# A change to a kernel

A Trainium2 kernel in raw Bass. Each change is traced through the code before it is run; then its result is given, and at the end why.

## The inputs

From the reference program:

~~~python
kernel_name = 'mk_adaln_attn_ffn_d1_seqx_r8_ee9bc7'
~~~

The reference program's inputs, by name, type and shape:

~~~text
x: float32 [8, 128, 512]
condB_codebook: float32 [8]
itok_B_0_7: int32 [8]
L0_cond_weight: float32 [512, 512]
L0_cond_scale_log: float32 [512, 4, 1]
L0_cond_lora_A: float32 [64, 512]
L0_cond_lora_B: float32 [512, 64]
L0_attn_Wqkv: float32 [512, 384]
L0_attn_bqkv: float32 [384]
L0_attn_Wo: float32 [128, 512]
L0_attn_bo: float32 [512]
L0_cond2_W: float32 [512, 512]
L0_cond2_Wr: float32 [8, 512]
L0_cond2_A: float32 [8, 16, 512]
L0_cond2_B: float32 [8, 512, 16]
L0_ffn_qweight: int32 [512, 512]
L0_ffn_scale: float32 []
L0_ffn_zero_point: float32 []
L0_ffn_bias: float32 [512]
~~~

## The kernel

This version passes the check below. Parts that the changes do not touch are left out, as marked.

~~~python
from contextlib import ExitStack
import concourse.bass as bass
from concourse import mybir
F32 = mybir.dt.float32
F32R = mybir.dt.float32r
I32 = mybir.dt.int32
U32 = mybir.dt.uint32
ALU = mybir.AluOpType
ACT = mybir.ActivationFunctionType
AX = mybir.AxisListType
P = 128
def block_kernel(nc, small_in, lora_in, hl_t, x_t, cond_w, q_t, moe_w, wo_t, exp_b, wqkv, ffn_bias, lang, out):
    BATCH, SEQ, C = out.shape
    CT = C // P
    HALVES = 2
    TPH = BATCH // HALVES
    HT = TPH * SEQ
    PAIRS = BATCH // 2
    PT = 2 * SEQ
    D = wo_t.shape[2]
    RANK = P // 2
    E, R = 8, 16
    ER = E * R
    HL = hl_t.shape[2]
    LEVELS = 8
    CUTS = LEVELS - 1
    GROUPS = CT * CT
    SOFTMAX_SCALE = float(D) ** -0.5
    LORA_COPIES = 2
    LORA_SCALE = 32.0 / 64.0 / LORA_COPIES
    CUT_GAIN = 2.0 ** 40
    LANG_BIAS = 5.0
    EXPERT_SCALE = 32.0 / 16.0
    CODEBOOK_FLOOR = 1e-8
    WARM_UP = 7
    DELTA_BANKS = (0, 1, 4, 5)
    X_LOADS = ("x0", "x0", "x1", "x1", "x2", "x2", "x2", "x2")
    HL_PARTS = ((0, 1), (2, 3), (4,), (5, 6, 7))
    assert SEQ == P and D == P and ER == P and HL == ER + E and HT == 512 and C == 512
    assert x_t.shape == (PAIRS, P, CT, PT)
    with ExitStack() as ctx:
        def sb(name, shape, dt=F32):
            return ctx.enter_context(nc.sbuf_tensor(name, shape, dt))
        def sem(name):
            return ctx.enter_context(nc.semaphore(name))
        SMALL = small_in.shape[1]
        small = sb("small", [P, SMALL])
        cb, ffn_scal = small[:, 0:LEVELS], small[:, LEVELS:LEVELS + 1]
        zero_point = small[:, LEVELS + 1:LEVELS + 2]
        qkv_bias, bo_col = small[:, LEVELS + 2:LEVELS + 5], small[:, LEVELS + 5:LEVELS + 5 + CT]
        scale = small[:, SMALL - GROUPS:SMALL]
        inv_scale = sb("inv_scale", [P, GROUPS])
        ffn_bias_bc = sb("ffn_bias_bc", [P, C])
        lang_i = sb("lang_i", [P, BATCH], I32)
        cb_tmp = sb("cb_tmp", [P, 4])
        levels = sb("levels", [P, LEVELS])
        floor = sb("floor", [P, GROUPS])
        cuts = sb("cuts", [P, CUTS])
        cut_bias = sb("cut_bias", [P, CUTS])
        ident = sb("ident", [P, P])
        ident_r = sb("ident_r", [P, P], F32R)
        blank = sb("blank", [P, P])
        lora = sb("lora", [P, 2, C])
        hlT = sb("hlT", [P, CT, HL])
        xT = sb("xT", [P, PAIRS, CT, PT])
        xT_hi = sb("xT_hi", [P, CT, BATCH * SEQ], F32R)
        xT_lo = sb("xT_lo", [P, CT, BATCH * SEQ], F32R)
        cond_n = sb("cond_n", [P, CT, C])
        q_i = sb("q_i", [P, CT, C], I32)
        moe = sb("moe", [P, CT, C])
        wqkv_n = sb("wqkv_n", [P, CT, 3 * D])
        split_a_hi = sb("split_a_hi", [P, CT, C], F32R)
        split_a_lo = sb("split_a_lo", [P, CT, C], F32R)
        split_b_hi = sb("split_b_hi", [P, CT, C], F32R)
        split_b_lo = sb("split_b_lo", [P, CT, C], F32R)
        G_hi = sb("G_hi", [P, CT, C], F32R)
# ... lines 77 to 82 left out
        woT = sb("woT", [P, CT, D])
        def as_tiles(ap):
            return ap.rearrange("p (t n) -> p t n", t=CT)
# ... lines 86 to 95 left out
        woG_hi = expb_hi[:, :, :].rearrange("p t n -> p (t n)")
        woG_lo = expb_lo[:, :, :].rearrange("p t n -> p (t n)")
        woHL = sb("woHL", [D, HL])
        boG = sb("boG", [P, C])
        y_bias = ffn_bias_bc
        hl_bias = sb("hl_bias", [P, HL])
        delta = sb("delta", [P, CT, C])
        cond_work = sb("cond_work", [P, 2, CT, C])
# ... lines 104 to 107 left out
        def place(ap, n):
            return ap[:, 2 * n:2 * n + 2, :]
# ... lines 110 to 119 left out
        lang_hot = sb("lang_hot", [P, BATCH, E])
        expert_no = sb("expert_no", [P, E])
        top = sb("top", [P, BATCH, 8])
        top_at = sb("top_at", [P, BATCH, 8], U32)
        top_exp = sb("top_exp", [P, BATCH])
        weight = sb("weight", [P, BATCH])
        gate = sb("gate", [P, BATCH, E])
        gate2 = sb("gate2", [P, BATCH, E])
        y_out = cond_work[:, :, :, :].rearrange("p a t c -> p (a t) c")
        EARLY = 7
        psum = [ctx.enter_context(nc.psum_tensor(f"psum{b}", [P, 512], F32)) for b in range(8)]
        LOADS = (["small", "lora_b", "lora_a", "hlT", "x0", "x1", "x2", "woT", "exp_b", "wqkv", "ffn_bias", "lang"]
                 + [f"{n}{o}" for n in ("q", "moe") for o in range(CT)] + ["cond_w0", "cond_w1"])
        loaded = {n: sem(f"ld_{n}") for n in LOADS}
        delta_done = sem("delta_done")
        G_done = sem("G_done")
        Bf_done = sem("Bf_done")
        woG_done = sem("woG_done")
        woHL_done = sem("woHL_done")
        boG_done = sem("boG_done")
        boHL_done = sem("boHL_done")
# ... lines 141 to 158 left out
        woG_hi_ready = sem("woG_hi_ready")
# ... lines 160 to 167 left out
        w_eff_hi_ready = sem("w_eff_hi_ready")
# ... lines 169 to 177 left out
        blank_ready = sem("blank_ready")
        expert_no_ready = sem("expert_no_ready")
        dve_step = sem("dve_step")
        levels_ready = sem("levels_ready")
        floor_ready = sem("floor_ready")
        picks_ready = sem("picks_ready")
        cut_bias_ready = sem("cut_bias_ready")
        w_ready = sem("w_ready")
        w_lo_ready = sem("w_lo_ready")
        ident_r_ready = sem("ident_r_ready")
        norm_first_ready = sem("norm_first_ready")
        picked = sem("picked")
        G_lo_ready = sem("G_lo_ready")
        Bf_lo_ready = sem("Bf_lo_ready")
        woG_lo_ready = sem("woG_lo_ready")
        lang_hot_ready = sem("lang_hot_ready")
        inv_scale_ready = sem("inv_scale_ready")
        wd_ready = sem("wd_ready")
        w_eff_ready = sem("w_eff_ready")
        w_eff_late_lo_ready = sem("w_eff_late_lo_ready")
        bo_G_ready = sem("bo_G_ready")
        bo_HL_ready = sem("bo_HL_ready")
        M_lo_ready = sem("M_lo_ready")
        max_ready = sem("max_ready")
        probs_ready = sem("probs_ready")
        oT_lo_ready = sem("oT_lo_ready")
        logits_ready = sem("logits_ready")
        hl_read = sem("hl_read")
        top_diff_ready = sem("top_diff_ready")
        gh_ready = sem("gh_ready")
        ghT_lo_ready = sem("ghT_lo_ready")
        y_ready = sem("y_ready")
        pool_step = sem("pool_step")
        ident_ready = sem("ident_ready")
        ones_ready = sem("ones_ready")
        y_bias_ready = sem("y_bias_ready")
        wd_late_ready = sem("wd_late_ready")
        norm_late_ready = sem("norm_late_ready")
        w_eff_lo_ready = sem("w_eff_lo_ready")
        level_late_set = sem("level_late_set")
        moe_lo_ready = sem("moe_lo_ready")
        expb_lo_ready = sem("expb_lo_ready")
        xT_lo_ready = sem("xT_lo_ready")
        woT_lo_ready = sem("woT_lo_ready")
        wqkv_ready = sem("wqkv_ready")
        hl_x_ready = sem("hl_x_ready")
# ... lines 224 to 226 left out
        def _(sp):
            def load(name, dst, src):
                sp.dma_start(dst, src).then_inc(loaded[name], 16)
            def load_proj_weights(o):
                load(f"q{o}", q_i[:, o, :], q_t[:, o, :])
                load(f"moe{o}", moe[:, o, :], moe_w[:, o, :])
            load("lora_b", lora[:, 0, :], lora_in[:, 0, :])
            load("small", small[:, :], small_in)
            load_proj_weights(0)
            load("cond_w0", cond_n[:, 0:2, :], cond_w[:, 0:2, :])
            load("hlT", hlT[:, :, :], hl_t)
            load("x0", xT[:, 0, :, :], x_t[0])
            load_proj_weights(1)
            load_proj_weights(2)
            load("cond_w1", cond_n[:, 2:4, :], cond_w[:, 2:4, :])
            load_proj_weights(3)
            load("x1", xT[:, 1, :, :], x_t[1])
            load("woT", woT[:, :, :], wo_t)
            load("exp_b", expb[:, :, :], exp_b)
            load("wqkv", wqkv_n[:, :, :], wqkv)
            load("x2", xT[:, 2:4, :, :].rearrange("p h t n -> p h (t n)"), x_t[2:4].rearrange("h p t n -> p h (t n)"))
            load("ffn_bias", ffn_bias_bc[:, :], ffn_bias.partition_broadcast(P))
            load("lang", lang_i[:, :], lang.partition_broadcast(P))
            for b in range(BATCH):
                sp.wait_ge(y_ready, b + 1)
                sp.dma_start(out[b], y_out[:, b, :]).then_inc(stored, 16)
            sp.wait_ge(stored, 16 * BATCH)
        def by_group(ap):
            return ap.rearrange("p (g n) -> p g n", n=P)
        def floor_of(h):
            return floor[:, GROUPS // 2 * h:GROUPS // 2 * (h + 1)].unsqueeze(2).to_broadcast([P, GROUPS // 2, P])
        def x_pair(pair):
            return slice(pair * PT, (pair + 1) * PT)
        def half(ap, h):
            return ap[:, 2 * h:2 * h + 2, :].rearrange("p t n -> p (t n)")
        def blocks(h):
            return cond_n[:, 2 * h:2 * h + 2, :].rearrange("p t (g n) -> p (t g) n", n=P)
        def nth(j, h):
            return CUTS * h + j
        @block.scalar
        def _(act):
            def rounded(hi, full, ready):
                act.activation(hi, full, ACT.Copy).then_inc(ready, 1)
            act.dma_start(lora[:, 1, :], lora_in[:, 1, :]).then_inc(loaded["lora_a"], 16)
            act.wait_ge(loaded["small"], 16)
            act.activation(scale, scale, ACT.Exp).then_inc(scale_ready, 1)
            def moe_hi(o):
                act.wait_ge(loaded[f"moe{o}"], 16)
                rounded(split_a_hi[:, o, :], moe[:, o, :], moe_hi_ready)
            def w_hi(o):
                act.wait_ge(w_ready, o + 1)
                rounded(split_b_hi[:, o, :], w_ffn[:, o, :], w_hi_ready)
            def beyond_cut(j, h):
                n = nth(j, h)
                if (j, h) == (0, 0):
                    act.wait_ge(norm_first_ready, 1)
                    act.wait_ge(cut_bias_ready, 1)
                elif j == 0:
                    act.wait_ge(norm_late_ready, 1)
                if n >= len(beyond):
                    act.wait_ge(picked, n - len(beyond) + 1)
                act.activation(beyond[n % len(beyond)], half(cond_n, h), ACT.Relu, bias=cut_bias[:, j:j + 1], scale=CUT_GAIN)\
                   .then_inc(beyond_ready, 1)
            def x_hi(pair):
                act.wait_ge(loaded[X_LOADS[2 * pair]], 16)
                act.wait_ge(loaded[X_LOADS[2 * pair + 1]], 16)
                rounded(xT_hi[:, :, x_pair(pair)], xT[:, pair, :, :], xT_hi_ready)
            def hl_raw(part, bank, at=0):
                ts = HL_PARTS[part]
                act.wait_ge(xhl_done, part + 1)
                act.activation(hl[:, ts[0]:ts[-1] + 1, :],
                               psum[bank][:, at:at + len(ts) * HL].rearrange("p (t n) -> p t n", t=len(ts)),
                               ACT.Copy).then_inc(hl_raw_ready, 1)
            def delta_out(o):
                act.wait_ge(delta_done, o + 1)
                act.activation(delta[:, o, :], psum[DELTA_BANKS[o]][:, :], ACT.Copy, scale=LORA_SCALE).then_inc(delta_ready, 1)
            def w_eff_hi(o):
                act.wait_ge(w_eff_ready, o + 1)
                rounded(split_a_hi[:, o, :], level[:, o, :], w_eff_hi_ready)
            def wqkv_round(o):
                act.wait_ge(loaded["wqkv"], 16)
                rounded(wqkv_hi[:, o, :], wqkv_n[:, o, :], wqkv_hi_ready)
            delta_out(0)
# ... lines 310 to 327 left out
            beyond_cut(5, 0)
            act.wait_ge(loaded["exp_b"], 16)
            rounded(expb_hi[:, 1:CT, :], expb[:, 1:CT, :], expb_hi_ready)
            beyond_cut(6, 0)
            for i in range(CT):
                act.wait_ge(G_done, i + 1)
                rounded(G_hi[:, i, :], psum[i][:, :], G_hi_ready)
            beyond_cut(0, 1)
# ... lines 336 to 354 left out
            beyond_cut(6, 1)
            act.wait_ge(loaded["woT"], 16)
            rounded(woT_hi, woT[:, :, :], woT_hi_ready)
            w_eff_hi(2)
# ... lines 359 to 361 left out
            for i in range(CT):
                act.wait_ge(M_done, i + 1)
                act.activation(split_b_hi[:, i, 0:3 * D], psum[i][:, 0:3 * D], ACT.Copy).then_inc(M_hi_ready, 1)
            def qkv_out(h, which, bank, n):
                act.wait_ge(qkvT_done, n)
                if which == 2:
                    act.activation(vT[:, h, :], psum[bank][:, :], ACT.Copy).then_inc(qkvT_ready, 1)
                else:
                    act.activation((qT, kT)[which][:, h, :], psum[bank][:, :], ACT.Identity,
                                   bias=qkv_bias[:, which:which + 1]).then_inc(qkvT_ready, 1)
            def v_out(h, bank):
                act.wait_ge(v_done, h + 1)
                act.activation(v[:, h, :], psum[bank][:, :], ACT.Copy).then_inc(v_ready, 1)
            def exps(h, bank):
                act.wait_ge(max_ready, h + 1)
                for b in range(TPH):
                    n = TPH * h + b
                    act.activation(probs[:, h, b * P:(b + 1) * P], psum[bank][:, b * P:(b + 1) * P], ACT.Exp,
                                   bias=neg_max[:, n:n + 1], scale=SOFTMAX_SCALE,
                                   accum_out=row_sum[:, n:n + 1]).then_inc(exp_ready, 1)
            def probsT_out(h, bank):
                act.wait_ge(probsT_done, h + 1)
                act.activation(probsT[:, h, :], psum[bank][:, :], ACT.Copy).then_inc(probsT_ready, 1)
            def oT_out(h, bank):
                act.wait_ge(oT_done, h + 1)
                act.activation(oT[:, h, :], psum[bank][:, :], ACT.Identity, bias=qkv_bias[:, 2:3])\
                   .then_inc(oT_ready, 1)
                act.wait_ge(oT_ready, h + 1)
                act.activation(oT_hi[:, h, :], oT[:, h, :], ACT.Copy).then_inc(oT_hi_ready, 1)
            def top_exps(h):
                act.wait_ge(top_diff_ready, h + 1)
                act.activation(top_exp[:, TPH * h:TPH * (h + 1)], top_exp[:, TPH * h:TPH * (h + 1)], ACT.Exp)\
                   .then_inc(top_exp_ready, 1)
            def ghT_out(h, bank):
                act.wait_ge(ghT_done, h + 1)
                act.activation(ghT_hi[:, h, :], psum[bank][:, :], ACT.Copy).then_inc(ghT_hi_ready, 1)
            qkv_out(0, 0, 0, 1)
            qkv_out(0, 1, 1, 2)
            act.wait_ge(woG_done, 1)
            rounded(woG_hi, psum[3][:, :], woG_hi_ready)
            qkv_out(0, 2, 2, 3)
            act.wait_ge(boHL_done, 1)
            act.activation(hl_bias[:, :], psum[1][:, 0:HL], ACT.Copy).then_inc(hl_bias_ready, 1)
            exps(0, 3)
            qkv_out(1, 2, 0, 4)
            v_out(0, 2)
            act.wait_ge(boG_done, 1)
            act.activation(boG[:, :], psum[1][:, :], ACT.Copy).then_inc(boG_ready, 1)
            probsT_out(0, 3)
            qkv_out(1, 1, 2, 5)
# ... lines 412 to 423 left out
        def _(pool):
            steps = [0]
            def alone(ins):
                steps[0] += 1
                ins.then_inc(pool_step, 1)
                pool.wait_ge(pool_step, steps[0])
            def rest(lo, full, hi, ready):
                pool.tensor_tensor(lo, full, hi, ALU.subtract).then_inc(ready, 1)
            alone(pool.memset(ident[:, :], 0.0))
            pool.affine_select(out=ident[:, :], in_=ident[:, :], compare_op=ALU.not_equal, fill=1.0,
                               base=0, pattern=[[-1, P]], channel_multiplier=1).then_inc(ident_ready, 1)
            pool.memset(ones[:, :], 1.0).then_inc(ones_ready, 1)
            def x_lo(pair):
                pool.wait_ge(xT_hi_ready, pair + 1)
                rest(xT_lo[:, :, x_pair(pair)], xT[:, pair, :, :], xT_hi[:, :, x_pair(pair)], xT_lo_ready)
            def wqkv_rest(o):
                pool.wait_ge(wqkv_hi_ready, o + 1)
                rest(wqkv_lo[:, o, :], wqkv_n[:, o, :], wqkv_hi[:, o, :], wqkv_ready)
            def w_eff_rest(o):
                pool.wait_ge(w_eff_hi_ready, o + 1)
                rest(split_a_lo[:, o, :], level[:, o, :], split_a_hi[:, o, :], w_eff_lo_ready)
            def moe_rest(o):
                pool.wait_ge(moe_hi_ready, o)
                rest(split_a_lo[:, o, :], moe[:, o, :], split_a_hi[:, o, :], moe_lo_ready)
# ... lines 448 to 451 left out
            pool.wait_ge(w_lo_ready, 3)
            pool.wait_ge(loaded["cond_w1"], 16)
            pool.wait_ge(delta_ready, CT)
            pool.tensor_tensor(cond_n[:, 2:4, :], cond_n[:, 2:4, :], delta[:, 2:4, :], ALU.add).then_inc(wd_late_ready, 1)
            pool.wait_ge(wd_late_ready, 1)
            pool.wait_ge(inv_scale_ready, 1)
# ... lines 458 to 470 left out
            wqkv_rest(3)
            pool.wait_ge(w_eff_late_lo_ready, 2)
            pool.wait_ge(woT_hi_ready, 1)
            rest(woT_lo, woT[:, :, :], woT_hi, woT_lo_ready)
            x_lo(2)
            x_lo(3)
            def hl_x(part):
                ts = HL_PARTS[part]
                t = slice(ts[0], ts[-1] + 1)
                pool.wait_ge(hl_raw_ready, part + 1)
                pool.wait_ge(hl_bias_ready, 1)
                alone(pool.tensor_tensor(hl[:, t, :], hl[:, t, :],
                                         hl_bias[:, :].unsqueeze(1).to_broadcast([P, len(ts), HL]), ALU.add))
                pool.wait_ge(lang_hot_ready, 1)
                pool.tensor_tensor(hl[:, t, ER:HL], hl[:, t, ER:HL], lang_hot[:, t, :], ALU.add)\
                    .then_inc(hl_x_ready, 1)
            hl_x(0)
            hl_x(1)
            hl_x(2)
            pool.wait_ge(boG_ready, 1)
            pool.wait_ge(loaded["ffn_bias"], 16)
            pool.tensor_tensor(y_bias[:, :], boG[:, :], ffn_bias_bc[:, :], ALU.add).then_inc(y_bias_ready, 1)
            hl_x(3)
        @block.vector
        def _(dve):
            steps = [0]
            def mark(ins):
                steps[0] += 1
                ins.then_inc(dve_step, 1)
                return steps[0]
            def alone(ins):
                dve.wait_ge(dve_step, mark(ins))
            dve.memset(blank[:, :], 0.0).then_inc(blank_ready, 1)
            for e in range(E):
                dve.memset(expert_no[:, e:e + 1], float(e)).then_inc(expert_no_ready, 1)
            dve.wait_ge(loaded["small"], 16)
            mark(dve.tensor_reduce(cb_tmp[:, 0:1], cb, AX.X, ALU.max))
            alone(dve.tensor_reduce(cb_tmp[:, 1:2], cb, AX.X, ALU.min))
# ... lines 509 to 518 left out
            def bo_hl():
                dve.wait_ge(loaded["hlT"], 16)
                at = mark(dve.tensor_scalar(bo_HL[:, :], hlT[:, 0, :], bo_col[:, 0:1], None, ALU.mult))
                for c in range(1, CT):
                    dve.wait_ge(dve_step, at)
                    ins = dve.scalar_tensor_tensor(bo_HL[:, :], hlT[:, c, :], bo_col[:, c:c + 1], bo_HL[:, :],
                                                   ALU.mult, ALU.add)
                    if c == CT - 1:
                        ins.then_inc(bo_HL_ready, 1)
                    else:
                        at = mark(ins)
            def keep(j, op, k):
                return mark(dve.tensor_tensor(cuts[:, j:j + 1], cuts[:, j:j + 1], cuts[:, k:k + 1], op))
            def w_full(o):
                dve.wait_ge(loaded[f"q{o}"], 16)
                dve.tensor_scalar(w_ffn[:, o, :], q_i[:, o, :], zero_point, ffn_scal, ALU.subtract, ALU.mult)\
                   .then_inc(w_ready, 1)
            def w_lo(o):
                dve.wait_ge(w_hi_ready, o)
                dve.tensor_tensor(split_b_lo[:, o, :], w_ffn[:, o, :], split_b_hi[:, o, :], ALU.subtract)\
                   .then_inc(w_lo_ready, 1)
            def w_delta_first():
                dve.wait_ge(loaded["cond_w0"], 16)
                dve.wait_ge(delta_ready, 2)
                dve.tensor_tensor(cond_n[:, 0:2, :], cond_n[:, 0:2, :], delta[:, 0:2, :], ALU.add).then_inc(wd_ready, 1)
            def pick(j, h):
                n = nth(j, h)
# ... lines 546 to 557 left out
            def w_eff(o):
                dve.wait_ge(picked, nth(CUTS - 1, o // 2) + 1)
                dve.tensor_tensor(level[:, o, :], level[:, o, :], delta[:, o, :], ALU.add).then_inc(w_eff_ready, 1)
            def w_eff_lo(o):
                dve.wait_ge(w_eff_hi_ready, o + 1)
                dve.tensor_tensor(split_a_lo[:, o, :], level[:, o, :], split_a_hi[:, o, :], ALU.subtract)\
                   .then_inc(w_eff_late_lo_ready, 1)
            def G_rest(i):
                dve.wait_ge(G_hi_ready, i + 1)
                dve.tensor_tensor(G_lo[:, i, :], psum[i][:, :], G_hi[:, i, :], ALU.subtract).then_inc(G_lo_ready, 1)
            dve.wait_ge(dve_step, cuts_at)
            keep(1, ALU.min, 3)
            keep(5, ALU.max, 3)
            kept = keep(4, ALU.max, 3)
            dve.wait_ge(ident_ready, 1)
            dve.tensor_copy(ident_r[:, :], ident[:, :]).then_inc(ident_r_ready, 1)
            dve.wait_ge(dve_step, kept)
            keep(0, ALU.min, 1)
            keep(2, ALU.max, 1)
            keep(4, ALU.min, 5)
            kept = keep(6, ALU.max, 5)
            dve.wait_ge(dve_step, kept)
            alone(dve.tensor_tensor(cuts[:, 2:3], cuts[:, 2:3], cuts[:, 3:4], ALU.min))
            dve.tensor_tensor(psum[EARLY][:, 0:CUTS * GROUPS].rearrange("p (j g) -> p j g", j=CUTS),
                              levels[:, 1:LEVELS].unsqueeze(2).to_broadcast([P, CUTS, GROUPS]),
                              scale.unsqueeze(1).to_broadcast([P, CUTS, GROUPS]), ALU.mult).then_inc(picks_ready, 1)
            dve.tensor_scalar(cut_bias[:, :], cuts[:, :], -CUT_GAIN, None, ALU.mult).then_inc(cut_bias_ready, 1)
            w_full(0)
# ... lines 586 to 621 left out
            for i in range(CT):
                dve.wait_ge(M_hi_ready, i + 1)
                dve.tensor_tensor(split_b_lo[:, i, 0:3 * D], psum[i][:, 0:3 * D], split_b_hi[:, i, 0:3 * D],
                                  ALU.subtract).then_inc(M_lo_ready, 1)
            dve.wait_ge(loaded["lang"], 16)
            alone(dve.tensor_copy(lang_f[:, :], lang_i[:, :]))
            dve.wait_ge(expert_no_ready, E)
            alone(dve.tensor_tensor(lang_hot[:, :, :], lang_f[:, :].unsqueeze(2).to_broadcast([P, BATCH, E]),
                                    expert_no[:, :].unsqueeze(1).to_broadcast([P, BATCH, E]), ALU.is_equal))
            dve.tensor_scalar(lang_hot[:, :, :], lang_hot[:, :, :], LANG_BIAS, None, ALU.mult).then_inc(lang_hot_ready, 1)
            bo_hl()
            dve.wait_ge(G_lo_ready, CT)
            parts = [part[:, c, :].bitcast(F32) for c in range(CT) for part in (G_hi, G_lo)]
            one = mark(dve.tensor_scalar(bo_G[:, :], parts[0], bo_col[:, 0:1], None, ALU.mult))
            for n in range(1, 2 * CT):
                dve.wait_ge(dve_step, one)
                one = mark(dve.scalar_tensor_tensor(bo_G[:, :], parts[n], bo_col[:, n // 2:n // 2 + 1], bo_G[:, :],
                                                    ALU.mult, ALU.add))
            dve.wait_ge(ones_ready, 1)
            mark(dve.tensor_copy(ones_r[:, :], ones[:, :]))
            dve.wait_ge(dve_step, one)
            dve.tensor_copy(bo_G_hi[:, :], bo_G[:, :]).then_inc(bo_G_ready, 1)
            dve.wait_ge(bo_G_ready, 1)
            dve.tensor_tensor(bo_G_lo[:, :], bo_G[:, :], bo_G_hi[:, :], ALU.subtract).then_inc(bo_G_ready, 1)
            dve.wait_ge(woG_hi_ready, 1)
            dve.tensor_tensor(woG_lo, psum[3][:, :], woG_hi, ALU.subtract).then_inc(woG_lo_ready, 1)
            def softmax_max(h, bank):
                dve.wait_ge(scores_done, h + 1)
                m = neg_max[:, TPH * h:TPH * (h + 1)]
                alone(dve.tensor_reduce(m, psum[bank][:, :].rearrange("p (b k) -> p b k", b=TPH), AX.X, ALU.max))
                dve.tensor_scalar(m, m, -SOFTMAX_SCALE, None, ALU.mult).then_inc(max_ready, 1)
            def softmax_norm(h):
                dve.wait_ge(exp_ready, TPH * (h + 1))
                s = row_sum[:, TPH * h:TPH * (h + 1)]
                alone(dve.reciprocal(s, s))
                pr = probs[:, h, :].rearrange("p (b k) -> p b k", b=TPH)
                dve.tensor_tensor(pr, pr, s.unsqueeze(2).to_broadcast([P, TPH, P]), ALU.mult).then_inc(probs_ready, 1)
            def o_lo(h):
                dve.wait_ge(oT_hi_ready, h + 1)
                dve.tensor_tensor(oT_lo[:, h, :], oT[:, h, :], oT_hi[:, h, :], ALU.subtract).then_inc(oT_lo_ready, 1)
            def gating(h, banks):
                t0 = TPH * h
                T = slice(t0, t0 + TPH)
                def add_o(pair, cols):
                    p = hl[:, t0 + 2 * pair:t0 + 2 * pair + 2, cols]
                    o = psum[banks[pair]][:, 0:2 * HL].rearrange("p (t n) -> p t n", t=2)[:, :, cols]
                    return dve.tensor_tensor(p, o, p, ALU.add)
                for pair in range(2):
                    dve.wait_ge(hl_done, 2 * h + pair + 1)
                    dve.wait_ge(hl_x_ready, pair + 1 if h == 0 else len(HL_PARTS))
                    add_o(pair, slice(ER, HL)).then_inc(logits_ready, 1)
                for t in range(t0, t0 + TPH):
                    dve.wait_ge(logits_ready, 2 * h + (t - t0) // 2 + 1)
                    last = mark(dve.max(top[:, t, :], hl[:, t, ER:HL]))
                dve.wait_ge(dve_step, last)
                dve.tensor_tensor(top_exp[:, T], top[:, T, 1], top[:, T, 0], ALU.subtract).then_inc(top_diff_ready, 1)
                for t in range(t0, t0 + TPH):
                    last = mark(dve.max_index(top_at[:, t, :], top[:, t, :], hl[:, t, ER:HL]))
                add_o(0, slice(0, ER)).then_inc(hl_read, 1)
                dve.wait_ge(dve_step, last)
                nos = expert_no[:, :].unsqueeze(1).to_broadcast([P, TPH, E])
                def over_experts(ap):
                    return ap.unsqueeze(2).to_broadcast([P, TPH, E])
                mark(dve.tensor_tensor(gate[:, T, :], nos, over_experts(top_at[:, T, 0]), ALU.is_equal))
                hot = mark(dve.tensor_tensor(gate2[:, T, :], nos, over_experts(top_at[:, T, 1]), ALU.is_equal))
                add_o(1, slice(0, ER)).then_inc(hl_read, 1)
                dve.wait_ge(top_exp_ready, h + 1)
                dve.wait_ge(dve_step, hot)
                one = mark(dve.tensor_tensor(gate2[:, T, :], gate2[:, T, :], over_experts(top_exp[:, T]), ALU.mult))
                both = mark(dve.tensor_scalar(weight[:, T], top_exp[:, T], 1.0, None, ALU.add))
                dve.wait_ge(dve_step, one)
                mark(dve.tensor_tensor(gate[:, T, :], gate[:, T, :], gate2[:, T, :], ALU.add))
                dve.wait_ge(dve_step, both)
                alone(dve.reciprocal(weight[:, T], weight[:, T]))
                alone(dve.tensor_tensor(gate[:, T, :], gate[:, T, :], over_experts(weight[:, T]), ALU.mult))
                dve.wait_ge(hl_read, 2 * h + 2)
                dve.tensor_tensor(gh[:, h, :].rearrange("p (t e r) -> p t e r", t=TPH, e=E),
                                  hl[:, T, 0:ER].rearrange("p t (e r) -> p t e r", e=E),
                                  gate[:, T, :].unsqueeze(3).to_broadcast([P, TPH, E, R]), ALU.mult)\
                   .then_inc(gh_ready, 1)
            def gh_lo(h, bank):
                dve.wait_ge(ghT_hi_ready, h + 1)
                dve.tensor_tensor(ghT_lo[:, h, :], psum[bank][:, :], ghT_hi[:, h, :], ALU.subtract)\
                   .then_inc(ghT_lo_ready, 1)
            def y_store(t):
                dve.wait_ge(y_done, t + 1)
                dve.wait_ge(y_bias_ready, 1)
                dve.tensor_tensor(y_out[:, t, :], psum[4 + t % 4][:, :], y_bias[:, :], ALU.add).then_inc(y_ready, 1)
            softmax_max(0, 3)
            softmax_norm(0)
            o_lo(0)
            gating(0, (1, 2))
            softmax_max(1, 0)
            gh_lo(0, 1)
            softmax_norm(1)
            for t in range(TPH):
                y_store(t)
            o_lo(1)
            gating(1, (2, 3))
            gh_lo(1, 0)
            for t in range(TPH, BATCH):
                y_store(t)
        @block.tensor
        def _(pe):
            def three(out_ap, l_hi, l_lo, r_hi, r_lo, first, last):
                pe.matmul(out_ap, l_hi, r_hi, start=first, stop=False)
                pe.matmul(out_ap, l_hi, r_lo, start=False, stop=False)
                return pe.matmul(out_ap, l_lo, r_hi, start=False, stop=last)
            pe.wait_ge(blank_ready, 1)
            def idle_turns(n):
                for _ in range(n):
                    pe.matmul(psum[6][:, 0:P], blank[:, :], blank[:, :], start=True, stop=True)
            idle_turns(WARM_UP)
            pe.wait_ge(loaded["lora_b"], 16)
            pe.wait_ge(loaded["lora_a"], 16)
            for o in range(CT):
                pe.matmul(psum[DELTA_BANKS[o]][:, :], lora[:, 0, o * P:(o + 1) * P], lora[:, 1, :], start=True, stop=True)\
                  .then_inc(delta_done, 1)
            def x_hl(part, bank, batches=None, base=0):
                for t in (batches or HL_PARTS[part]):
                    pe.wait_ge(loaded[X_LOADS[t]], 16)
                    at, s = base + (t - HL_PARTS[part][0]) * HL, slice(t % 2 * SEQ, (t % 2 + 1) * SEQ)
                    for c in range(CT):
                        mm = pe.matmul(psum[bank][:, at:at + HL], xT[:, t // 2, c, s], hlT[:, c, :],
                                       start=(c == 0), stop=(c == CT - 1))
                if t == HL_PARTS[part][-1]:
                    mm.then_inc(xhl_done, 1)
            def G_first():
                pe.wait_ge(w_ready, 1)
                pe.wait_ge(loaded["moe0"], 16)
                for i in range(CT):
                    if i in DELTA_BANKS:
                        pe.wait_ge(delta_ready, i + 1)
                    pe.matmul(psum[i][:, :], moe[:, 0, i * P:(i + 1) * P], w_ffn[:, 0, :], start=True, stop=False)
            def G_product(o):
                pe.wait_ge(moe_hi_ready, o)
                pe.wait_ge(w_hi_ready, o)
                for i in range(CT):
                    pe.matmul(psum[i][:, :], split_a_hi[:, o, i * P:(i + 1) * P], split_b_hi[:, o, :],
                              start=False, stop=False)
                pe.wait_ge(w_lo_ready, o)
                for i in range(CT):
                    pe.matmul(psum[i][:, :], split_a_hi[:, o, i * P:(i + 1) * P], split_b_lo[:, o, :],
                              start=False, stop=False)
                pe.wait_ge(moe_lo_ready, o)
                for i in range(CT):
                    s = slice(i * P, (i + 1) * P)
                    pe.matmul(psum[i][:, :], split_a_lo[:, o, s], split_b_hi[:, o, :], start=False, stop=False)
                    if o == CT - 1:
                        pe.matmul(psum[i][:, s], ident_r[:, :], ident_r[:, :], start=False, stop=True)\
                          .then_inc(G_done, 1)
            G_first()
            pe.wait_ge(loaded["hlT"], 16)
            x_hl(0, 6)
            G_product(1)
            G_product(2)
            pe.wait_ge(ident_r_ready, 1)
            G_product(3)
            pe.wait_ge(delta_ready, CT)
            x_hl(1, 5)
            pe.wait_ge(loaded["woT"], 16)
            pe.wait_ge(hl_raw_ready, 1)
            for c in range(CT):
                mm = pe.matmul(psum[6][:, 0:HL], woT[:, c, :], hlT[:, c, :], start=(c == 0), stop=(c == CT - 1))
            mm.then_inc(woHL_done, 1)
            x_hl(2, 6, base=HL)
            pe.wait_ge(loaded["exp_b"], 16)
            pe.matmul(psum[4][:, :], expb[:, 0, :], w_ffn[:, 0, :], start=True, stop=False)
            pe.wait_ge(expb_lo_ready, 1)
            for o in range(1, CT):
                mm = three(psum[4][:, :], expb_hi[:, o, :], expb_lo[:, o, :], split_b_hi[:, o, :],
                           split_b_lo[:, o, :], False, o == CT - 1)
            mm.then_inc(Bf_done, 1)
            def y_x(t, channels=range(CT)):
                for c in channels:
                    s = slice(t * SEQ, (t + 1) * SEQ)
                    three(psum[4 + t % 4][:, :], xT_hi[:, c, s], xT_lo[:, c, s], G_hi[:, c, :], G_lo[:, c, :],
                          c == 0, False)
            def y_o(t):
                h, s = t // TPH, slice((t % TPH) * SEQ, (t % TPH + 1) * SEQ)
                three(psum[4 + t % 4][:, :], oT_hi[:, h, s], oT_lo[:, h, s], woG_hi, woG_lo, False, False)
            def y_gh(t):
                h, s = t // TPH, slice((t % TPH) * SEQ, (t % TPH + 1) * SEQ)
                three(psum[4 + t % 4][:, :], ghT_hi[:, h, s], ghT_lo[:, h, s], Bf_hi[:, :], Bf_lo[:, :], False, True)\
                    .then_inc(y_done, 1)
            def M_part(o, i):
                return three(psum[i][:, 0:3 * D], split_a_hi[:, o, i * P:(i + 1) * P], split_a_lo[:, o, i * P:(i + 1) * P],
                             wqkv_hi[:, o, :], wqkv_lo[:, o, :], o == 0, o == CT - 1)
            def wo_G(bank):
                pe.wait_ge(woT_lo_ready, 1)
                for c in range(CT):
                    mm = three(psum[bank][:, :], woT_hi[:, c, :], woT_lo[:, c, :], G_hi[:, c, :], G_lo[:, c, :],
                               c == 0, c == CT - 1)
                mm.then_inc(woG_done, 1)
            pe.wait_ge(G_lo_ready, CT)
            pe.wait_ge(xT_lo_ready, 1)
# ... lines 818 to 825 left out
            for o in range(2):
                pe.wait_ge(wqkv_ready, o + 1)
                pe.wait_ge(w_eff_lo_ready, o + 1)
                for i in range(CT):
                    M_part(o, i)
            pe.wait_ge(picked, HALVES * CUTS)
            y_x(3)
            pe.wait_ge(wqkv_ready, CT)
            for i in range(CT):
                for o in range(2, CT):
                    pe.wait_ge(w_eff_late_lo_ready, o - 1)
                    mm = M_part(o, i)
                mm.then_inc(M_done, 1)
            def qkv(h, which, bank):
                for i in range(CT):
                    if (h, which) == (0, 0):
                        pe.wait_ge(M_lo_ready, i + 1)
                    m = slice(which * D, (which + 1) * D)
                    s = slice(h * HT, (h + 1) * HT)
                    mm = three(psum[bank][:, :], split_b_hi[:, i, m], split_b_lo[:, i, m], xT_hi[:, i, s],
                               xT_lo[:, i, s], i == 0, i == CT - 1)
                mm.then_inc(qkvT_done, 1)
            pe.wait_ge(ident_ready, 1)
            def v_rows(h, bank):
                for b in range(TPH):
                    mm = pe.transpose(psum[bank][:, b * P:(b + 1) * P], vT[:, h, b * P:(b + 1) * P], ident[:, :])
                mm.then_inc(v_done, 1)
            def scores(h, bank):
                for b in range(TPH):
                    s = slice(b * P, (b + 1) * P)
                    mm = pe.matmul(psum[bank][:, s], qT[:, h, s], kT[:, h, s], start=True, stop=True)
                mm.then_inc(scores_done, 1)
            def probs_turn(h, bank):
                pe.wait_ge(probs_ready, h + 1)
                for b in range(TPH):
                    s = slice(b * P, (b + 1) * P)
                    mm = pe.transpose(psum[bank][:, s], probs[:, h, s], ident[:, :])
                mm.then_inc(probsT_done, 1)
            def attend(h, bank):
                pe.wait_ge(probsT_ready, h + 1)
                pe.wait_ge(v_ready, h + 1)
                for b in range(TPH):
                    s = slice(b * P, (b + 1) * P)
                    mm = pe.matmul(psum[bank][:, s], v[:, h, s], probsT[:, h, s], start=True, stop=True)
                mm.then_inc(oT_done, 1)
            def o_hl(h, pair, bank):
                for t in range(2):
                    s = slice((2 * pair + t) * P, (2 * pair + t + 1) * P)
                    mm = pe.matmul(psum[bank][:, t * HL:(t + 1) * HL], oT[:, h, s], woHL[:, :], start=True, stop=True)
                mm.then_inc(hl_done, 1)
            def gh_turn(h, bank):
                pe.wait_ge(gh_ready, h + 1)
                for b in range(TPH):
                    s = slice(b * P, (b + 1) * P)
                    mm = pe.transpose(psum[bank][:, s], gh[:, h, s], ident[:, :])
                mm.then_inc(ghT_done, 1)
            qkv(0, 0, 0)
            qkv(0, 1, 1)
            wo_G(3)
            qkv(0, 2, 2)
            pe.wait_ge(qkvT_ready, 2)
            pe.wait_ge(woG_lo_ready, 1)
            scores(0, 3)
            pe.wait_ge(ones_ready, 1)
            pe.wait_ge(bo_HL_ready, 1)
            pe.matmul(psum[1][:, 0:HL], ones[:, :], bo_HL[:, :], start=True, stop=True).then_inc(boHL_done, 1)
            pe.wait_ge(xT_lo_ready, PAIRS)
            qkv(1, 2, 0)
            pe.wait_ge(hl_bias_ready, 1)
            pe.wait_ge(bo_G_ready, 2)
            pe.matmul(psum[1][:, :], ones_r[:, :], bo_G_hi[:, :], start=True, stop=False)
            pe.matmul(psum[1][:, :], ones_r[:, :], bo_G_lo[:, :], start=False, stop=True).then_inc(boG_done, 1)
            pe.wait_ge(qkvT_ready, 3)
            v_rows(0, 2)
# ... lines 900 to 906 left out
            pe.wait_ge(woHL_ready, 1)
            pe.wait_ge(boG_ready, 1)
            o_hl(0, 0, 1)
            pe.wait_ge(qkvT_ready, 5)
            o_hl(0, 1, 2)
            pe.wait_ge(qkvT_ready, 6)
            scores(1, 0)
            pe.wait_ge(oT_hi_ready, 1)
            pe.wait_ge(oT_lo_ready, 1)
            for t in range(TPH):
                y_o(t)
            x_hl(3, 3, (5,))
            gh_turn(0, 1)
            x_hl(3, 3, (6, 7))
            v_rows(1, 2)
            pe.wait_ge(ghT_hi_ready, 1)
            pe.wait_ge(ghT_lo_ready, 1)
            for t in range(TPH):
                y_gh(t)
            probs_turn(1, 0)
            pe.wait_ge(y_ready, 1)
            y_x(4)
            attend(1, 1)
            pe.wait_ge(y_ready, 2)
            y_x(5)
            pe.wait_ge(oT_ready, 2)
# ... lines 933 to 938 left out
            y_o(5)
            pe.wait_ge(y_ready, 3)
            y_x(6)
            y_o(6)
            gh_turn(1, 0)
            pe.wait_ge(y_ready, 4)
            y_x(7, range(0, CT - 1))
            pe.wait_ge(ghT_hi_ready, 2)
            pe.wait_ge(ghT_lo_ready, 2)
            for t in range(TPH, BATCH - 1):
                y_gh(t)
            y_x(7, range(CT - 1, CT))
            y_o(7)
            y_gh(7)
_INPUTS = ["small", "lora", "hl_t", "x_t", "cond_w", "q_t", "moe_w", "wo_t", "exp_b", "wqkv", "ffn_bias", "lang"]
def layouts(i):
    import numpy as np
    a = {n: np.asarray(v) for n, v in i.items()}
    def tiles(m):
        return m.reshape(-1, P, m.shape[-1]).transpose(1, 0, 2)
    def all_rows(v):
        return np.broadcast_to(v.reshape(1, -1), (P, v.size))
    def columns(v):
        return v.reshape(-1, P).T
    x = a["x"]
    n_exp, rank, ch = a["L0_cond2_A"].shape
    pairs = x.shape[0] // 2
    lora_bt, lora_a = a["L0_cond_lora_B"].T, a["L0_cond_lora_A"]
    laid = {
        "small": np.concatenate([all_rows(a["condB_codebook"]), all_rows(a["L0_ffn_scale"]),
                                 all_rows(a["L0_ffn_zero_point"]), columns(a["L0_attn_bqkv"]),
                                 columns(a["L0_attn_bo"]),
                                 tiles(a["L0_cond_scale_log"].reshape(ch, -1)).reshape(P, -1)], axis=1),
        "lora": np.stack([np.concatenate([lora_bt, lora_bt]), np.concatenate([lora_a, lora_a])], axis=1),
        "hl_t": tiles(np.concatenate([a["L0_cond2_A"].reshape(n_exp * rank, ch), a["L0_cond2_Wr"]]).T),
        "x_t": x.reshape(pairs, 2 * x.shape[1], ch // P, P).transpose(0, 3, 2, 1),
        "cond_w": tiles(a["L0_cond_weight"]),
        "q_t": tiles(a["L0_ffn_qweight"].T),
        "moe_w": tiles(a["L0_cond2_W"]),
        "wo_t": tiles(a["L0_attn_Wo"].T),
        "exp_b": tiles(a["L0_cond2_B"].transpose(1, 0, 2).reshape(ch, n_exp * rank)),
        "wqkv": tiles(a["L0_attn_Wqkv"]),
        "ffn_bias": a["L0_ffn_bias"],
        "lang": a["itok_B_0_7"],
    }
    return {n: np.ascontiguousarray(laid[n]) for n in _INPUTS}
def kernel(**inputs):
    import concourse.bacc as bacc
    from concourse.bass_utils import run_bass_kernel_spmd
    nc = bacc.Bacc("TRN2", target_bir_lowering=False, num_devices=1)
    arrays = layouts(inputs)
    args = [nc.dram_tensor("in_" + n, a.shape, mybir.dt.from_np(a.dtype), kind="ExternalInput").ap()
            for n, a in arrays.items()]
    out = nc.dram_tensor("out", inputs["x"].shape, F32, kind="ExternalOutput").ap()
    block_kernel(nc, *args, out)
    result = run_bass_kernel_spmd(nc, [{"in_" + n: a for n, a in arrays.items()}], core_ids=[0])
    return result.results[0]["out"]
~~~

## The check

Each version is built for the chip and then run in the instruction-level simulator with its race detector on. The run must end, and the outputs must be finite and agree with the reference within bounds. A version can fail by a data race, a semaphore race, a deadlock, NaN or inf, wrong values, a read of memory that it has not written, or a refusal by the build. The simulator fills memory that was never written with NaN and refuses most reads of bytes that still belong to an earlier tile. The race detector takes semaphore waits and drains, with what follows from them, as order. Queue order serves between TensorE's matmuls and transposes, except in the row-tile case below; on another engine it does not order a compute instruction's write after an earlier compute instruction's read, whatever the distance. It also counts as data races, when nothing orders them, two engines on one PSUM bank and 32-partition quadrant, reads included; two matmuls from different row tiles of one tiling mode into one bank and quadrant; and two Pool instructions in which different Q7 cores both read or both write the same 16 partitions, the cores being counted from each operand's start partition. A wait on an engine's compute instruction covers its earlier compute instructions. Most reads of SBUF or PSUM bytes last written under another tensor's name are refused, padding included.

## Change 1, to the kernel above

~~~diff
--- before.py
+++ after.py
@@ -9,7 +9,7 @@
 ACT = mybir.ActivationFunctionType
 AX = mybir.AxisListType
 P = 128
-def block_kernel(nc, small_in, lora_in, hl_t, x_t, cond_w, q_t, moe_w, wo_t, exp_b, wqkv, ffn_bias, lang, out):
+def block_kernel(nc, small_in, lora_in, hl_t, x_t, cond_w, q_t, moe_w, wo_t, exp_b, wqkv, ffn_bias, lang, x_r, wo_r, bo, out):
     BATCH, SEQ, C = out.shape
     CT = C // P
     HALVES = 2
@@ -58,7 +58,6 @@
         cuts = sb("cuts", [P, CUTS])
         cut_bias = sb("cut_bias", [P, CUTS])
         ident = sb("ident", [P, P])
-        ident_r = sb("ident_r", [P, P], F32R)
         blank = sb("blank", [P, P])
         lora = sb("lora", [P, 2, C])
         hlT = sb("hlT", [P, CT, HL])
@@ -126,9 +125,13 @@
         gate = sb("gate", [P, BATCH, E])
         gate2 = sb("gate2", [P, BATCH, E])
         y_out = cond_work[:, :, :, :].rearrange("p a t c -> p (a t) c")
+        bias_rows = bo_rows = lora[:, 1, :]
+        wo_rows = lora[:, 0, :]
+        woG = woT[:, :, :].rearrange("p t n -> p (t n)")
         EARLY = 7
         psum = [ctx.enter_context(nc.psum_tensor(f"psum{b}", [P, 512], F32)) for b in range(8)]
-        LOADS = (["small", "lora_b", "lora_a", "hlT", "x0", "x1", "x2", "woT", "exp_b", "wqkv", "ffn_bias", "lang"]
+        LOADS = (["small", "lora_b", "lora_a", "hlT", "x0", "x1", "x2", "woT", "exp_b", "wqkv", "ffn_bias", "lang",
+                  "x_rows0", "x_rows1", "wo_rows", "bo"]
                  + [f"{n}{o}" for n in ("q", "moe") for o in range(CT)] + ["cond_w0", "cond_w1"])
         loaded = {n: sem(f"ld_{n}") for n in LOADS}
         delta_done = sem("delta_done")
@@ -184,11 +187,11 @@
         cut_bias_ready = sem("cut_bias_ready")
         w_ready = sem("w_ready")
         w_lo_ready = sem("w_lo_ready")
-        ident_r_ready = sem("ident_r_ready")
         norm_first_ready = sem("norm_first_ready")
         picked = sem("picked")
         G_lo_ready = sem("G_lo_ready")
         Bf_lo_ready = sem("Bf_lo_ready")
+        woG_ready = sem("woG_ready")
         woG_lo_ready = sem("woG_lo_ready")
         lang_hot_ready = sem("lang_hot_ready")
         inv_scale_ready = sem("inv_scale_ready")
@@ -206,11 +209,13 @@
         top_diff_ready = sem("top_diff_ready")
         gh_ready = sem("gh_ready")
         ghT_lo_ready = sem("ghT_lo_ready")
+        x_bias_ready = sem("x_bias_ready")
         y_ready = sem("y_ready")
         pool_step = sem("pool_step")
         ident_ready = sem("ident_ready")
         ones_ready = sem("ones_ready")
         y_bias_ready = sem("y_bias_ready")
+        bias_rows_ready = sem("bias_rows_ready")
         wd_late_ready = sem("wd_late_ready")
         norm_late_ready = sem("norm_late_ready")
         w_eff_lo_ready = sem("w_eff_lo_ready")
@@ -247,6 +252,13 @@
             load("x2", xT[:, 2:4, :, :].rearrange("p h t n -> p h (t n)"), x_t[2:4].rearrange("h p t n -> p h (t n)"))
             load("ffn_bias", ffn_bias_bc[:, :], ffn_bias.partition_broadcast(P))
             load("lang", lang_i[:, :], lang.partition_broadcast(P))
+            sp.wait_ge(w_eff_lo_ready, 2)
+            sp.wait_ge(w_eff_late_lo_ready, 2)
+            load("wo_rows", wo_rows, wo_r)
+            load("bo", bo_rows, bo.partition_broadcast(P))
+            for h in range(HALVES):
+                load(f"x_rows{h}", y_out[:, TPH * h:TPH * (h + 1), :],
+                     x_r[TPH * h:TPH * (h + 1)].rearrange("b s c -> s b c"))
             for b in range(BATCH):
                 sp.wait_ge(y_ready, b + 1)
                 sp.dma_start(out[b], y_out[:, b, :]).then_inc(stored, 16)
@@ -397,8 +409,8 @@
                 act.activation(ghT_hi[:, h, :], psum[bank][:, :], ACT.Copy).then_inc(ghT_hi_ready, 1)
             qkv_out(0, 0, 0, 1)
             qkv_out(0, 1, 1, 2)
-            act.wait_ge(woG_done, 1)
-            rounded(woG_hi, psum[3][:, :], woG_hi_ready)
+            act.wait_ge(woG_ready, 1)
+            rounded(woG_hi, woG, woG_hi_ready)
             qkv_out(0, 2, 2, 3)
             act.wait_ge(boHL_done, 1)
             act.activation(hl_bias[:, :], psum[1][:, 0:HL], ACT.Copy).then_inc(hl_bias_ready, 1)
@@ -484,12 +496,15 @@
                 pool.wait_ge(lang_hot_ready, 1)
                 pool.tensor_tensor(hl[:, t, ER:HL], hl[:, t, ER:HL], lang_hot[:, t, :], ALU.add)\
                     .then_inc(hl_x_ready, 1)
+            pool.wait_ge(loaded["ffn_bias"], 16)
+            pool.wait_ge(loaded["bo"], 16)
+            pool.tensor_tensor(bias_rows, bo_rows, ffn_bias_bc[:, :], ALU.add).then_inc(bias_rows_ready, 1)
             hl_x(0)
             hl_x(1)
             hl_x(2)
             pool.wait_ge(boG_ready, 1)
-            pool.wait_ge(loaded["ffn_bias"], 16)
-            pool.tensor_tensor(y_bias[:, :], boG[:, :], ffn_bias_bc[:, :], ALU.add).then_inc(y_bias_ready, 1)
+            pool.wait_ge(bias_rows_ready, 1)
+            pool.tensor_tensor(y_bias[:, :], boG[:, :], bias_rows, ALU.add).then_inc(y_bias_ready, 1)
             hl_x(3)
         @block.vector
         def _(dve):
@@ -569,8 +584,6 @@
             keep(1, ALU.min, 3)
             keep(5, ALU.max, 3)
             kept = keep(4, ALU.max, 3)
-            dve.wait_ge(ident_ready, 1)
-            dve.tensor_copy(ident_r[:, :], ident[:, :]).then_inc(ident_r_ready, 1)
             dve.wait_ge(dve_step, kept)
             keep(0, ALU.min, 1)
             keep(2, ALU.max, 1)
@@ -637,6 +650,9 @@
                 dve.wait_ge(dve_step, one)
                 one = mark(dve.scalar_tensor_tensor(bo_G[:, :], parts[n], bo_col[:, n // 2:n // 2 + 1], bo_G[:, :],
                                                     ALU.mult, ALU.add))
+            dve.wait_ge(woG_done, 1)
+            dve.wait_ge(loaded["wo_rows"], 16)
+            dve.tensor_tensor(woG, psum[3][:, :], wo_rows, ALU.add).then_inc(woG_ready, 1)
             dve.wait_ge(ones_ready, 1)
             mark(dve.tensor_copy(ones_r[:, :], ones[:, :]))
             dve.wait_ge(dve_step, one)
@@ -644,7 +660,7 @@
             dve.wait_ge(bo_G_ready, 1)
             dve.tensor_tensor(bo_G_lo[:, :], bo_G[:, :], bo_G_hi[:, :], ALU.subtract).then_inc(bo_G_ready, 1)
             dve.wait_ge(woG_hi_ready, 1)
-            dve.tensor_tensor(woG_lo, psum[3][:, :], woG_hi, ALU.subtract).then_inc(woG_lo_ready, 1)
+            dve.tensor_tensor(woG_lo, woG, woG_hi, ALU.subtract).then_inc(woG_lo_ready, 1)
             def softmax_max(h, bank):
                 dve.wait_ge(scores_done, h + 1)
                 m = neg_max[:, TPH * h:TPH * (h + 1)]
@@ -703,12 +719,19 @@
                 dve.wait_ge(ghT_hi_ready, h + 1)
                 dve.tensor_tensor(ghT_lo[:, h, :], psum[bank][:, :], ghT_hi[:, h, :], ALU.subtract)\
                    .then_inc(ghT_lo_ready, 1)
+            def x_bias(h):
+                dve.wait_ge(loaded[f"x_rows{h}"], 16)
+                dve.wait_ge(y_bias_ready, 1)
+                T = slice(TPH * h, TPH * (h + 1))
+                dve.tensor_tensor(y_out[:, T, :], y_out[:, T, :], y_bias[:, :].unsqueeze(1).to_broadcast([P, TPH, C]),
+                                  ALU.add).then_inc(x_bias_ready, 1)
             def y_store(t):
                 dve.wait_ge(y_done, t + 1)
-                dve.wait_ge(y_bias_ready, 1)
-                dve.tensor_tensor(y_out[:, t, :], psum[4 + t % 4][:, :], y_bias[:, :], ALU.add).then_inc(y_ready, 1)
+                dve.wait_ge(x_bias_ready, t // TPH + 1)
+                dve.tensor_tensor(y_out[:, t, :], psum[4 + t % 4][:, :], y_out[:, t, :], ALU.add).then_inc(y_ready, 1)
             softmax_max(0, 3)
             softmax_norm(0)
+            x_bias(0)
             o_lo(0)
             gating(0, (1, 2))
             softmax_max(1, 0)
@@ -716,6 +739,7 @@
             softmax_norm(1)
             for t in range(TPH):
                 y_store(t)
+            x_bias(1)
             o_lo(1)
             gating(1, (2, 3))
             gh_lo(1, 0)
@@ -765,17 +789,15 @@
                               start=False, stop=False)
                 pe.wait_ge(moe_lo_ready, o)
                 for i in range(CT):
-                    s = slice(i * P, (i + 1) * P)
-                    pe.matmul(psum[i][:, :], split_a_lo[:, o, s], split_b_hi[:, o, :], start=False, stop=False)
+                    mm = pe.matmul(psum[i][:, :], split_a_lo[:, o, i * P:(i + 1) * P], split_b_hi[:, o, :],
+                                   start=False, stop=(o == CT - 1))
                     if o == CT - 1:
-                        pe.matmul(psum[i][:, s], ident_r[:, :], ident_r[:, :], start=False, stop=True)\
-                          .then_inc(G_done, 1)
+                        mm.then_inc(G_done, 1)
             G_first()
             pe.wait_ge(loaded["hlT"], 16)
             x_hl(0, 6)
             G_product(1)
             G_product(2)
-            pe.wait_ge(ident_r_ready, 1)
             G_product(3)
             pe.wait_ge(delta_ready, CT)
             x_hl(1, 5)
@@ -884,7 +906,7 @@
             wo_G(3)
             qkv(0, 2, 2)
             pe.wait_ge(qkvT_ready, 2)
-            pe.wait_ge(woG_lo_ready, 1)
+            pe.wait_ge(woG_ready, 1)
             scores(0, 3)
             pe.wait_ge(ones_ready, 1)
             pe.wait_ge(bo_HL_ready, 1)
@@ -913,6 +935,7 @@
             scores(1, 0)
             pe.wait_ge(oT_hi_ready, 1)
             pe.wait_ge(oT_lo_ready, 1)
+            pe.wait_ge(woG_lo_ready, 1)
             for t in range(TPH):
                 y_o(t)
             x_hl(3, 3, (5,))
@@ -950,7 +973,8 @@
             y_x(7, range(CT - 1, CT))
             y_o(7)
             y_gh(7)
-_INPUTS = ["small", "lora", "hl_t", "x_t", "cond_w", "q_t", "moe_w", "wo_t", "exp_b", "wqkv", "ffn_bias", "lang"]
+_INPUTS = ["small", "lora", "hl_t", "x_t", "cond_w", "q_t", "moe_w", "wo_t", "exp_b", "wqkv", "ffn_bias", "lang",
+           "x_r", "wo_r", "bo"]
 def layouts(i):
     import numpy as np
     a = {n: np.asarray(v) for n, v in i.items()}
@@ -980,6 +1004,9 @@
         "wqkv": tiles(a["L0_attn_Wqkv"]),
         "ffn_bias": a["L0_ffn_bias"],
         "lang": a["itok_B_0_7"],
+        "x_r": x,
+        "wo_r": a["L0_attn_Wo"],
+        "bo": a["L0_attn_bo"],
     }
     return {n: np.ascontiguousarray(laid[n]) for n in _INPUTS}
 def kernel(**inputs):
~~~

### Trace

1. Hunks in order.
- The signature gains `x_r, wo_r, bo`, and `ident_r` goes.
- `bo_rows`/`bias_rows` alias `lora[:, 1, :]`, `wo_rows` aliases `lora[:, 0, :]`, and `woG` aliases `woT`.
- Four load semaphores, `woG_ready`, `x_bias_ready` and `bias_rows_ready` are added. `ident_r_ready` goes.
- SP waits for `w_eff_lo_ready` 2 and `w_eff_late_lo_ready` 2, then loads Wo, bo and x (into `y_out`, which is `cond_work`).
- ACT rounds `woG` from SBUF instead of psum3.
- Pool forms `bias_rows` before `hl_x(0)`, and `y_bias` uses it.
- DVE drops the ident copy, adds Wo to psum3 into `woG`, takes `woG_lo` from `woG`, and gains `x_bias`. `y_store` adds in place.
- PE drops the identity matmul, and `G_done` moves to the last split product. `scores(0, 3)` waits on `woG_ready`. `woG_lo_ready` is awaited before `y_o`.
- The host layouts gain three arrays.

2. Is the arithmetic the same? Before, psum[i] held G plus the identity block `s`, so x, Wo and bo each met G+I. Now `y_x` gives xG and x comes from `x_rows`. `woG` = Wo·G + Wo. The bias is bo·G + (bo + ffn_bias). The other printed readers of G are `bo_G` (parts of `G_hi`, `G_lo`) and `wo_G`, and both get their missing identity term back. Each is added exactly once: `x_bias(h)` for x, `tensor_tensor(woG, psum[3], wo_rows, ALU.add)` for Wo, and `bias_rows` for bo.

3. Shapes. `wo_t` is `tiles(Wo.T)` with shape [128, 4, D=128], so Wo is [128, 512] and matches `lora[:, 0, :]`. In `wo_G` the output partition is D and the columns are C, the same layout as Wo. bo has 512 elements, since `bo_col` has CT columns of 128, and it is broadcast over partitions exactly like `ffn_bias`. `x_r[4h:4h+4]` becomes [128, 4, 512] and matches `y_out[:, 4h:4h+4, :]`. The last dimension is contiguous. `y_out[:, b, :]` is stored to `out[b]`, so rows agree. `_INPUTS` ends with `"x_r", "wo_r", "bo"`, the order of the new parameters.

4. G accumulation. For o=1 and o=2, `stop=False`. For o=3, each i has `stop=True` and increments `G_done`, giving 4. ACT waits i+1 for i=0..3. Each bank's last matmul carries the increment, so ACT cannot read a bank with a write outstanding. The removed DVE wait on `ident_ready` guarded only the copy; PE still has its own `pe.wait_ge(ident_ready, 1)` before the transposes.

5. Do the lora loads overwrite live bytes? The printed readers are the four delta matmuls. ACT waits for `delta_done` and raises `delta_ready`; Pool waits `pool.wait_ge(delta_ready, CT)` before the late half is normalised. The late picks follow `norm_late_ready`, `w_eff(2)` waits for the picks, `w_eff_hi` follows it, and `w_eff_lo` follows that. SP's `sp.wait_ge(w_eff_late_lo_ready, 2)` therefore stands behind all four matmuls, and behind both original lora DMAs that PE awaited.

6. Does the x load overwrite live `cond_work`? The alias lines 104 to 107 are left out, so the full occupancy is unseen. The names `level` and `beyond` are candidates. `level` tiles 0 and 1 are last read by Pool `w_eff_rest`, whose second increment SP awaits; it follows ACT's `w_eff_hi`. Tiles 2 and 3 are last read by DVE `w_eff_lo`, twice, also after ACT's rounding. `beyond` is consumed by picks, and `w_eff` of tile 2 waits for `nth(6, 1) + 1` = 14 picks. Those printed users are closed by the two SP waits. If another tensor such as `probs` or `gh` sat in `cond_work`, the early load would matter; no printed line places one there.

7. `woT` reused as `woG`. Its readers are the `woHL` matmuls on PE, ACT `rounded(woT_hi, ...)` and Pool `rest(woT_lo, ...)`. `wo_G` waits for `woT_lo_ready`, which Pool raises after `woT_hi_ready`; `woG_done` comes from PE after the earlier woHL group. DVE waits for `woG_done` before writing. All readers are ordered, and the tensor's own name is still `woT`, so no foreign bytes are read. Both operands are F32, one input in PSUM and one in SBUF, which VectorE may take according to the Trainium skill's page on PSUM.

8. Bank 3. ACT and `woG_lo` formerly read it; now only the DVE add does. PE's `scores(0, 3)` waits for `woG_ready`, raised by that add's completion. ACT writes `woG_hi` after `woG_ready`, hence after PE's Bf matmuls on `expb_hi`, which precede `woG_done`. `woG_lo` reads `woG` after `woG_hi_ready`, so the DVE read-after-write is covered by a semaphore chain. The Trainium skill (VectorE page) warns that program order alone does not cover it. PE reads `woG_hi` and `woG_lo` in `y_o` only after the moved `pe.wait_ge(woG_lo_ready, 1)`, and the printed `y_o(5)` and later ones come after it.

9. Pool. `bias_rows` is an in-place add over all 128 partitions from partition 0, after both loads. The `y_bias` write overwrites `ffn_bias_bc`, which the first add reads: is that ordered? `pool.wait_ge(bias_rows_ready, 1)` stands between, covering also the read of `bias_rows`. Core shares coincide, since every operand starts at partition 0.

10. `y_out` order. `x_bias(0)` waits for `x_rows0` (16) and `y_bias_ready`. `y_store(0)` waits for `x_bias_ready` 1, and `y_store(4)` and `y_store(7)` wait for 2. In-place reads thus follow the completed bias add. The SP store of tile b waits for `y_ready` b+1. `x_bias(1)` touches tiles 4..7 while stores of 0..3 may be running, so the tiles are disjoint.

11. Could `x_bias(0)` deadlock DVE before `o_lo(0)`? It needs `y_bias`, so Pool must finish `hl_x(0..2)` and ACT must raise `boG_ready`. ACT passes `exps(0, 3)` (DVE's max was earlier), then `qkv_out(1, 2, 0, 4)`, `v_out(0, 2)`, then boG. PE reaches `v_rows(0, 2)` after `bo_G_ready` 2, given by DVE before softmax. `hl_x` needs raw parts 1..3, `hl_bias_ready` from ACT before `exps`, and `lang_hot_ready` from DVE earlier. Part 3 of the raw copies comes from `x_hl(2, 6, base=HL)`, ahead of Bf on PE; ACT's copy is in a left-out range. `hl_x(3)` comes after `y_bias`, so its late PE input is not in the chain. None of the printed steps needs `oT_lo_ready`.

12. Could the earlier `woG` wait deadlock? DVE waits for `woG_done` after M_lo and `bo_hl`. PE reaches `wo_G` via `qkv(0, 0, 0)`, needing M_lo (done), and `woT_lo_ready`, which Pool raises before any new Pool wait. ACT needs `woG_ready` only after two qkv copies. The SP loads of Wo and bo need w_eff signals that precede M, and SP has issued all older loads already. No cycle.

13. Space: `ident_r` frees 512 bytes per partition and nothing is allocated. Semaphores grow by six net.

14. Forecast: a pass. The riskiest new access is the x_rows DMA into `cond_work`, closed for `level` by the two SP waits on the w_eff residuals. The remaining doubt is the unseen alias lines.

Verdict before the run: it passes the check (chance of passing: 83 in 100).

### Result

The version passed the check.

## Why change 1 passed

A near version failed with a data race:

~~~text
RaceCondition: Single-core race (core 0)
WRITE(cond_work) without proper synchronization with prior op READ(cond_work) which is Pool instruction #18, but this WRITE is only synchronized with Pool instructions through #15. The current op is SDMA packets on HWDGE queue of SP (qSPDynamicHW) engines 0,1,2,3,4,5,6,7,8,9,10,11,12,13,14,15 (#23 on engine 0).
Prior Instruction I-294 :  PL TensorTensor wait:S[w_eff_hi_ready]>=1 out=[dt.float32r@split_a_lo_set:[[2048, 128], [1, 512]]] in=[dt.float32@cond_work_set:[[4096, 128], [1, 512]], dt.float32r@split_a_hi_set:[[2048, 128], [1, 512]]] op=AluOpType.subtract  update:S[w_eff_lo_ready]++1
[cut]
~~~

From that version to this one:

~~~diff
--- before.py
+++ after.py
@@ -253,4 +253,5 @@
             load("ffn_bias", ffn_bias_bc[:, :], ffn_bias.partition_broadcast(P))
             load("lang", lang_i[:, :], lang.partition_broadcast(P))
+            sp.wait_ge(w_eff_lo_ready, 2)
             sp.wait_ge(w_eff_late_lo_ready, 2)
             load("wo_rows", wo_rows, wo_r)
~~~

The easiest place to break is the early reuse of `cond_work`: `y_out` is a view of it, and SP now loads `x_rows0` and `x_rows1` there while `level` has been living in the same tensor. `level` has two groups of last readers in the printed code. DVE `w_eff_lo` reads the late tiles and raises `w_eff_late_lo_ready`. Pool `w_eff_rest` reads the early tiles and raises `w_eff_lo_ready`. Neither signal implies the other, since both sides wait only for ACT's `w_eff_hi_ready`. `sp.wait_ge(w_eff_lo_ready, 2)` covers the Pool reads.

The near version lacks exactly that line. Its message names I-294, a Pool subtract with `wait:S[w_eff_hi_ready]>=1`, reading `cond_work` and updating `w_eff_lo_ready`: `w_eff_rest(0)`. The DMA write was ordered only through Pool instruction #15, and the read is #18. The writer is likely one of the `x_rows` loads, the only printed SP loads into `cond_work`; the message gives the tensor and SP's queue, not the load.

The deciding rule comes from the check and the message: a write after a compute instruction's read on another engine needs a semaphore path from the completion of that reader, or of a later compute instruction or an explicit drain on its engine. The remaining changes hold by their own waits, such as `woG_done` before `woG` is written.

On a chip. No chip run of this version is shown, and a pass in the simulator leaves that open.

The trace in hindsight. The forecast was right. Step 6 decided it: it names both reader groups and both SP waits, and the near version's message confirms that the Pool wait is needed. Recounted: 14 picks from `nth(6, 1) + 1`, six semaphores net (seven added, one removed), and 512 bytes freed.

Step 6 left open the alias lines 104 to 107, and the placing of `beyond` and `level` in `cond_work` was a guess there; the message shows the operand of `w_eff_rest` in `cond_work`. The pass settles for the checker that no other tensor there is raced. Steps 5 and 11 also rested on left-out calls on ACT, Pool and DVE; the run ended without race or deadlock.

To carry over. When a DMA is moved early into a reused buffer, list every engine that last reads the old contents and check for a wait that covers the completion of each one's last read; a signal from a sibling reader that waits on the same producer does not cover it.
